# Two-layer conditioned transformer: attention, top-2 expert MLP, then a dense MLP

A Trainium2 kernel in raw Bass, and a series of changes to it. Each change is traced through the code, then its result is given.

The sync, vector, scalar and tensor engines walk the same stage list SCHED, which is unrolled in Python. S_AT and T_AT number the PSUM bank fills, so s_full and t_full announce a filled bank and s_free and t_free return it. The tensor engine does the projections, transposes, scores and weighted sums. The scalar engine evacuates T_BANKS and computes exponentials and GELU, while the vector engine does norms, maxima, splits and residuals. The sync engine moves q, k and the row maxima into Qs and Ks and loads later weights, and the gpsimd engine prepares split weight stacks; semaphores order everything across engines.

## The inputs

The reference program's inputs, by name, type and shape:

~~~text
x: float32 [2, 512, 144]
cond_1152: float32 [2, 144]
L0_cond_w_adaln: float32 [144, 864]
L0_cond_b_adaln: float32 [864]
L0_cond_w_qkv: float32 [144, 432]
L0_cond_b_qkv: float32 [432]
L0_cond_w_proj: float32 [144, 144]
L0_cond_b_proj: float32 [144]
L0_cond_w_gate: float32 [144, 4]
L0_cond_w1: float32 [4, 144, 576]
L0_cond_b1: float32 [4, 576]
L0_cond_w2: float32 [4, 576, 144]
L0_cond_b2: float32 [4, 144]
L1_cond_w_qkv: float32 [144, 432]
L1_cond_b_qkv: float32 [432]
L1_cond_w_proj: float32 [144, 144]
L1_cond_b_proj: float32 [144]
L1_cond_w_fc1: float32 [144, 576]
L1_cond_b_fc1: float32 [576]
L1_cond_w_fc2: float32 [576, 144]
L1_cond_b_fc2: float32 [144]
L1_cond_w_ada: float32 [144, 864]
L1_cond_b_ada: float32 [864]
~~~

## The kernel

This version passes the check below. Parts that the changes do not touch are left out, as marked.

~~~python
from contextlib import ExitStack
import concourse.bass as bass
from concourse import mybir
F32 = mybir.dt.float32
BF16 = mybir.dt.bfloat16
I32 = mybir.dt.int32
ALU = mybir.AluOpType
ACT = mybir.ActivationFunctionType
AX = mybir.AxisListType
P = 128
B, N, C = 2, 512, 144
NT = N // P
NH, HD = 16, 9
CR = C - P
E, HID = 4, 4 * C
CH = E * HID // P
E2 = E // 2
CHH = CH // 2
CH1 = -(-HID // P)
L = 2
EPS = 1e-6
SCALE = HD ** -0.5
PARTS = 3
PAIRS = PARTS * PARTS * HD
MROW = 96
MPARTS = 2
SROWS = MROW + MPARTS
G = 4
HG = NH // G
UNIT_LEAD = 7
OW = 32
STACK = {0: ((0, 2), (16, 1), (32, 0)), 1: ((49, 1), (65, 0)), 2: ((82, 0),)}
BIAS_ROWS = (48, 81, 98)
ROWS = 99
MASK1, MASK2 = 49, 82
WCOLS = {}
_at = 0
for _name, _n in (("qkv0", 3 * C), ("proj0", C), ("gate", E), ("w1", E * HID),
                  ("qkv1", 3 * C), ("proj1", C), ("fc1", HID)):
    WCOLS[_name] = (_at, _n)
    _at += _n
WN = _at
def schedule():
    s = [("ada", 0, 0), ("lnstat",), ("ln", 0, 0), ("ada", 0, 1), ("ada", 0, 2), ("turn", 0, 0, "a"), ("ln", 0, 1),
         ("qkv", 0, 0), ("turn", 0, 1, "a"), ("qkv", 0, 1)]
    for u in range(UNIT_LEAD):
        s += [("max", 0, u)] + ([("ada", 1, u)] if u < 3 else [])
    for l in range(L):
        n0 = B * l
        after = {(4, 3): [("osplit", l, 0)], (5, 0): [("turn", l, 0, "a")], (5, 1): [("proj", l, 0), ("ln", l, 2)],
                 (6, 3): [("turn", l, 0, "b")]}
        if l == 0:
            after[7, 0] = [("gate", 0)]
        else:
            after[0, 2] = [("turn", l, 1, "a")]
            after[0, 3] = [("qkv", l, 1)]
        for g in range(B * HG):
            for k in range(NT):
                s += [("slot", n0, g, k)] + after.get((g, k), [])
        s += [("tail", n0, 0)]
        if l == 0:
            s += [("fc1", 0, 0, 0, 5), ("tail", n0, 1), ("tail", n0, 2), ("osplit", l, 1), ("fc1", 0, 0, 5, CHH),
                  ("turn", l, 1, "a"), ("fc2", 0, 0, 0), ("proj", l, 1), ("ln", l, 3), ("fc2", 0, 0, 1),
                  ("fc1", 0, 1, 0, CHH), ("turn", l, 1, "b"), ("fc2", 0, 1, 0), ("gate", 1), ("fc2", 0, 1, 1),
                  ("ln", 1, 0), ("fc1", 1, 0, 0, CHH), ("turn", 1, 0, "a"), ("fc2", 1, 0, 0), ("qkv", 1, 0),
                  ("fc2", 1, 0, 1)]
            s += [("fc1", 1, 1, 0, 6), ("max", B, 0), ("fc1", 1, 1, 6, CHH), ("max", B, 1), ("fc2", 1, 1, 0),
                  ("max", B, 2), ("max", B, 3), ("fc2", 1, 1, 1), ("ln", 1, 1), ("max", B, 4), ("max", B, 5),
                  ("max", B, 6)]
        else:
            s += [("mlp1", 0), ("tail", n0, 1), ("tail", n0, 2), ("osplit", l, 1), ("turn", l, 1, "a"),
                  ("proj", l, 1), ("ln", l, 3), ("mlp2", 0), ("turn", l, 1, "b"), ("mlp1", 1), ("mlp2", 1)]
    return s
SCHED = schedule()
def unit_of(stage):
    u = stage[2] if stage[0] == "max" else NT * stage[2] + stage[3] + UNIT_LEAD if stage[0] == "slot" else None
    return u if u is not None and u < B * NH else None
def turns_pair(stage):
    if stage[0] not in ("max", "slot"):
        return None
    u = stage[2] if stage[0] == "max" else NT * stage[2] + stage[3] + UNIT_LEAD
    return (NH * stage[1] + u) // 2 - 1 if u % 2 == 0 and 2 <= u <= B * NH else None
def finishes(stage):
    if stage[0] == "slot" and stage[2]:
        return stage[2] - 1, stage[3]
    if stage[0] == "tail":
        return B * HG - 1, stage[2]
    return None, None
def banks_used(stage):
    kind, s, t = stage[0], 0, 0
    if kind == "ada":
        t = B
    elif kind == "turn":
        t = 2
    elif kind == "qkv":
        t = 3 + NT // 2
    elif kind == "proj":
        s = NT // 2
    elif kind == "gate":
        s = 1
    elif kind == "fc1":
        t = stage[4] - stage[3]
    elif kind == "fc2":
        s = NT
    elif kind == "mlp1":
        t = CH1
    elif kind == "mlp2":
        s = NT
    if kind == "slot":
        t += G
    u = unit_of(stage)
    if u is not None:
        s += NT
    if turns_pair(stage) is not None:
        t += 1
    if finishes(stage)[1] == 2:
        s += 1
    return s, t
S_AT, T_AT = [0], [0]
# ... lines 120 to 123 left out
WHERE = {}
for _i, _stage in enumerate(SCHED):
    WHERE[_stage] = _i
PAIR_STAGE = [i for i, stage in enumerate(SCHED) if turns_pair(stage) is not None]
def pair_turned(pair):
    return T_AT[PAIR_STAGE[pair] + 1]
def tile_used(i):
    _, l, b, buf = SCHED[i]
    if buf == "b":
        return max(j for j, s in enumerate(SCHED)
                   if j > i and (s[:2] == ("fc1", b) if l == 0 else s == ("mlp1", b)))
    return min(j for j, s in enumerate(SCHED) if j > i and s[0] in ("qkv", "proj"))
BACK_STAGE = [i for i, stage in enumerate(SCHED) if finishes(stage)[1] == 2]
def turned_back(gn):
    return S_AT[BACK_STAGE[gn] + 1]
def scores_ended(n):
    n0, b = n - n % B, n % B
    return T_AT[WHERE[("slot", n0, HG * (b + 1) - 1, NT - 1)]] + G
def hidden_parts(e):
    lo, parts = (e % E2) * HID, []
    while lo < (e % E2 + 1) * HID:
        hi = min((lo // P + 1) * P, (e % E2 + 1) * HID)
        parts.append((lo // P, lo % P, lo % P + hi - lo))
        lo = hi
    return parts
def build(nc, t, out):
    ctx = ExitStack()
    with ctx:
        def sb(name, shape, dt=F32):
            return ctx.enter_context(nc.sbuf_tensor(name, shape, dt))
        def sem(name):
            return ctx.enter_context(nc.semaphore(name))
        banks = [ctx.enter_context(nc.psum_tensor(f"bank{i}", [P, 512], F32)) for i in range(8)]
        S_BANKS, T_BANKS, O_BANKS = banks[0:3], banks[3:6], banks[6:8]
        NS, NTB = len(S_BANKS), len(T_BANKS)
        qk_dram = nc.dram_tensor("qk_parts", (B * L, 2, PARTS, HD * NH, N), BF16, kind="Internal").ap()
        ident = sb("ident", [P, P])
        identb = sb("identb", [P, P], BF16)
        ones = sb("ones", [P, P])
        mask1 = sb("mask1", [P, 1])
        mask2 = sb("mask2", [P, 1])
        before = sb("before", [P, E, E])
        wqkv = [sb(f"wqkv{l}", [P, 3 * C]) for l in range(L)]
        wqk = [sb(f"wqk{l}", [P, 2 * C]) for l in range(L)]
        wqk_stk = [sb(f"wqk_stk{l}", [ROWS, 2 * C], BF16) for l in range(L)]
        wproj = [sb(f"wproj{l}", [P, C]) for l in range(L)]
# ... lines 170 to 216 left out
        lg = sb("lg", [P, NT, E])
        cmp = sb("cmp", [P, 2, NT, E, E])
        rank = sb("rank", [P, NT, E])
        gmax = sb("gmax", [P, NT])
        gex = sb("gex", [P, NT, E])
        gsum = sb("gsum", [P, NT])
        cw = [sb(f"cw{b}", [P, NT, E]) for b in range(B)]
        y = sb("y", [P, NT, C])
        attn = sb("attn", [P, NT, C])
        ld_x = [sem(f"ld_x{b}") for b in range(B)]
        ld_c = sem("ld_c")
        ld_ada = [sem(f"ld_ada{l}") for l in range(L)]
        ld_qkv = sem("ld_qkv")
        ld_raw = [sem("ld_raw0"), sem("ld_raw1")]
        ld_w = sem("ld_w")
        c_ready = sem("c_ready")
        buf_ready = sem("buf_ready")
        s_full, s_free = sem("s_full"), sem("s_free")
        t_full, t_free = sem("t_full"), sem("t_free")
        silu_exp = sem("silu_exp")
        silu_done = sem("silu_done")
        w_split = sem("w_split")
        w_ready = sem("w_ready")
        pool_step = sem("pool_step")
        nat_ready = sem("nat_ready")
        qk_split = sem("qk_split")
        qk_out = [sem(f"qk_out{n}") for n in range(B * L)]
        qk_in = [sem(f"qk_in{n}") for n in range(B * L)]
        m_first = sem("m_first")
        m_split = sem("m_split")
        m_in = [sem(f"m_in{i}") for i in range(4)]
        p_used = sem("p_used")
        o_copied = sem("o_copied")
        x_ready = sem("x_ready")
        logit_ready = sem("logit_ready")
        gate_exp = sem("gate_exp")
        cw_ready = sem("cw_ready")
        dve_step = sem("dve_step")
        stored = sem("stored")
        block = ctx.enter_context(nc.Block())
        @block.sync
        def _(sp):
            def row(v):
                return v.rearrange("(a n) -> a n", a=1)
            names = (("L0_cond_w_adaln", "L0_cond_b_adaln"), ("L1_cond_w_ada", "L1_cond_b_ada"))
            for b in range(B):
                sp.dma_start(x[:, b], t["x"][b].rearrange("(t p) c -> p t c", p=P)).then_inc(ld_x[b], 16)
            for l, (w, bias) in enumerate(names):
                sp.dma_start(wada[l], t[w][0:P]).then_inc(ld_ada[l], 16)
                sp.dma_start(wadar[l][0:CR], t[w][P:C]).then_inc(ld_ada[l], 16)
                sp.dma_start(wadar[l][CR:CR + 1], row(t[bias])).then_inc(ld_ada[l], 16)
                if l == 0:
                    sp.dma_start(wqkv[0][:, :], t["L0_cond_w_qkv"][0:P]).then_inc(ld_qkv, 16)
            def load_weights():
                sp.wait_ge(t_full, T_AT[WHERE[("ada", 1, 2)] + 1])
                sp.dma_start(wproj[0][:, :], t["L0_cond_w_proj"][0:P]).then_inc(ld_w, 16)
                sp.dma_start(wgate[:, :], t["L0_cond_w_gate"][0:P]).then_inc(ld_w, 16)
                sp.dma_start(w1[:, :].rearrange("c (e h) -> c e h", e=E),
                             t["L0_cond_w1"][:, 0:P, :].rearrange("e c h -> c e h")).then_inc(ld_w, 16)
                w2f = t["L0_cond_w2"].rearrange("e h c -> (e h) c")
                sp.dma_start(w2[:, :].rearrange("p (k c) -> p k c", c=C),
                             w2f.rearrange("(k p) c -> p k c", p=P)).then_inc(ld_w, 16)
                sp.dma_start(wqkv[1][:, :], t["L1_cond_w_qkv"][0:P]).then_inc(ld_w, 16)
                sp.dma_start(wproj[1][:, :], t["L1_cond_w_proj"][0:P]).then_inc(ld_w, 16)
                sp.dma_start(wfc1[:, :], t["L1_cond_w_fc1"][0:P]).then_inc(ld_w, 16)
                full = HID // P
                sp.dma_start(wfc2[:, 0:full, :],
                             t["L1_cond_w_fc2"][0:full * P].rearrange("(k p) c -> p k c", p=P)).then_inc(ld_w, 16)
                sp.dma_start(wfc2[0:HID - full * P, full, :], t["L1_cond_w_fc2"][full * P:HID]).then_inc(ld_w, 16)
                sp.dma_start(b2bc[:, :, :], t["L0_cond_b2"].partition_broadcast(P)).then_inc(ld_w, 16)
                sp.dma_start(bfc2[:, :], t["L1_cond_b_fc2"].partition_broadcast(P)).then_inc(ld_w, 16)
            for i, stage in enumerate(SCHED):
                if stage[0] == "qkv":
# ... lines 290 to 293 left out
                    for c, w, r, rows, lo in ((0, 0, 0, main, 0), (1, 1, 0, main, 0),
                                              (2, 0, 0, NH, main), (2, 1, NH, NH, main)):
                        sp.wait_ge(qk_split, 3 * n + c + 1)
                        sp.dma_start(parts[w, :, lo:lo + rows, :].rearrange("i r n -> r i n"),
                                     qkp[n][r:r + rows, c, :, :]).then_inc(qk_out[n], 16)
                    sp.wait_ge(qk_out[n], 4 * 16)
                    if n < B:
                        sp.wait_ge(buf_ready, n + 1)
                    else:
                        sp.wait_ge(t_full, scores_ended(n - B))
                    src = parts[1].rearrange("j (d h) n -> (j d) (h n)", h=NH)
                    sp.dma_start(Ks[b][0:PAIRS, :, :],
                                 src.unsqueeze(0).to_broadcast([PARTS, PARTS * HD, NH * N])).then_inc(qk_in[n], 16)
                    for i_ in range(PARTS):
                        r = HD * PARTS * i_
                        src = parts[0, i_].rearrange("(d h) n -> d (h n)", h=NH)
                        sp.dma_start(Qs[b][r:r + HD * PARTS, :, :],
                                     src.unsqueeze(0).to_broadcast([PARTS, HD, NH * N])).then_inc(qk_in[n], 16)
                if stage == ("ada", 1, 2):
                    load_weights()
                pair = turns_pair(stage)
                if pair is not None:
                    n, h = 2 * pair // NH, 2 * pair % NH
                    sp.wait_ge(t_free, T_AT[i + 1])
                    if n < B:
                        sp.wait_ge(buf_ready, n + 1)
                    else:
                        sp.wait_ge(t_full, scores_ended(n - B))
                    sp.dma_start(Qs[n % B][MROW:SROWS, h:h + 2, :], mT[:, pair % 2, :]).then_inc(m_in[pair % 4], 16)
        @block.gpsimd
        def _(pool):
            G_ = nc.gpsimd
            sources = {"qkv0": ("L0_cond_w_qkv", "L0_cond_b_qkv"), "proj0": ("L0_cond_w_proj", "L0_cond_b_proj"),
                       "gate": ("L0_cond_w_gate", None), "w1": ("L0_cond_w1", "L0_cond_b1"),
                       "qkv1": ("L1_cond_w_qkv", "L1_cond_b_qkv"), "proj1": ("L1_cond_w_proj", "L1_cond_b_proj"),
                       "fc1": ("L1_cond_w_fc1", "L1_cond_b_fc1")}
            def load_raw(name):
                done = ld_raw[name != "qkv0"]
                w, bias = sources[name]
                a, n = WCOLS[name]
                for rows in STACK.values():
                    lo, k = rows[0][0], len(rows)
                    if name == "w1":
                        for e in range(E):
                            src = t[w][e, P:C, :].unsqueeze(0).to_broadcast([k, CR, HID])
                            pool.dma_start(wraw[lo:lo + k * CR, a + e * HID:a + (e + 1) * HID], src).then_inc(done, 16)
                    else:
                        src = t[w][P:C, :].unsqueeze(0).to_broadcast([k, CR, n])
                        pool.dma_start(wraw[lo:lo + k * CR, a:a + n], src).then_inc(done, 16)
                for r in BIAS_ROWS:
                    if bias is not None:
                        src = t[bias].rearrange("e h -> (e h)") if name == "w1" else t[bias]
                        pool.dma_start(wraw[r:r + 1, a:a + n], src.rearrange("(o n) -> o n", o=1)).then_inc(done, 16)
            step = [0]
            def link(ins):
                step[0] += 1
                ins.then_inc(pool_step, 1)
                pool.wait_ge(pool_step, step[0])
            def split_weights(a, n):
                raw, stk = wraw[:, a:a + n], wstk[:, a:a + n]
                link(G_.tensor_copy(stk, raw))
                link(G_.tensor_scalar(stk, stk, mask1[0:ROWS, 0:1], 0.0, ALU.mult, ALU.add))
                link(G_.tensor_tensor(raw, raw, stk, ALU.add))
                link(G_.tensor_copy(stk, raw))
                link(G_.tensor_scalar(stk, stk, mask2[0:ROWS, 0:1], 0.0, ALU.mult, ALU.add))
                return G_.tensor_tensor(stk, raw, stk, ALU.add)
# ... lines 360 to 394 left out
        def _(dve):
            V = nc.vector
            step = [0]
            def link(ins):
                step[0] += 1
                ins.then_inc(dve_step, 1)
                dve.wait_ge(dve_step, step[0])
            def take(at):
                dve.wait_ge(s_full, at + 1)
                return S_BANKS[at % NS]
            turn_stages = [i for i, stage in enumerate(SCHED) if stage[0] == "turn"]
            prepared = [0]
            def natural_free():
                if prepared[0]:
                    dve.wait_ge(t_full, T_AT[turn_stages[prepared[0] - 1] + 1])
                prepared[0] += 1
            def split_stack(src):
                col = {part: [r for rows in STACK.values() for r, q in rows if q == part] for part in range(PARTS)}
                at = {part: [stN[:, :, r:r + CR] for r in rows] for part, rows in col.items()}
                yield V.tensor_copy(at[0][0], src)
                V.tensor_copy(at[0][1], at[0][0])
                V.tensor_copy(at[0][2], at[0][0])
                yield V.tensor_tensor(rest[:, :, :], src, at[0][0], ALU.subtract)
                yield V.tensor_copy(at[1][0], rest[:, :, :])
                yield V.tensor_copy(at[1][1], at[1][0])
                V.tensor_tensor(at[2][0], rest[:, :, :], at[1][0], ALU.subtract).then_inc(nat_ready, 1)
            def heads_innermost(l):
                a = WCOLS[f"qkv{l}"][0]
                for src, dst in ((wqkv[l][:, :], wqk[l][:, :]), (wstk[:, a:a + 3 * C], wqk_stk[l][:, :])):
                    for w in range(2):
                        ins = V.tensor_copy(dst[:, w * P:(w + 1) * P].rearrange("p (d h) -> p d h", h=NH),
                                      src[:, w * C:(w + 1) * C].rearrange("p (h d) -> p d h", d=HD)[:, 0:HD - 1, :])
                    ins = V.tensor_copy(dst[:, 2 * P:2 * C], src[:, HD - 1:2 * C:HD])
                ins.then_inc(w_ready, 1)
            def norm_stats(bs):
                for b in range(B)[bs]:
                    for k in range(NT):
                        ins = V.bn_stats(stats[:, b, k, :], x[:, b, k, :])
                yield ins
                for b in range(B)[bs]:
                    for k in range(NT):
                        ins = V.bn_aggr(mv[:, b, k, :], stats[:, b, k, :])
                yield ins
                yield V.tensor_scalar(var[:, bs, :], mv[:, bs, :, 1], EPS, None, ALU.add)
                r, bits = rs[:, bs, :], rs[:, bs, :].bitcast(I32)
                yield V.tensor_single_scalar(bits, var[:, bs, :].bitcast(I32), 1, ALU.arith_shift_right)
                yield V.tensor_scalar(bits, bits, -1.0, float(0x5F3759DF), ALU.mult, ALU.add)
                for _ in range(3):
                    yield V.tensor_tensor(nw[:, bs, 0, :], r, r, ALU.mult)
                    yield V.scalar_tensor_tensor(nw[:, bs, 1, :], nw[:, bs, 0, :], -0.5, var[:, bs, :],
                                                 ALU.mult, ALU.mult)
                    yield V.scalar_tensor_tensor(r, nw[:, bs, 1, :], 1.5, r, ALU.add, ALU.mult)
            def norm_apply(l, b, shift, scale):
                natural_free()
                for k in range(NT):
                    ins = V.scalar_tensor_tensor(hN[:, k, :], x[:, b, k, :], mv[:, b, k, 0:1], mod[l][:, b, scale, :],
                                                 ALU.subtract, ALU.mult)
                yield ins
                for k in range(NT):
                    ins = V.scalar_tensor_tensor(hN[:, k, :], hN[:, k, :], rs[:, b, k:k + 1], mod[l][:, b, shift, :],
                                                 ALU.mult, ALU.add)
                yield ins
                yield from split_stack(hN[:, :, P:C])
            waiting = []
            def advance():
                while waiting:
                    gen, last = waiting[0]
                    if last is not None:
                        dve.wait_ge(dve_step, last)
                    ins = next(gen, None)
                    if ins is not None:
                        step[0] += 1
                        ins.then_inc(dve_step, 1)
                        waiting[0] = (gen, step[0])
                        return
                    waiting.pop(0)
            def finish():
                while waiting:
                    advance()
            def run(gen):
                finish()
                waiting.append((gen, None))
                finish()
            def split_max_first(pair, s_at):
                if pair >= 2:
                    dve.wait_ge(t_full, pair_turned(pair - 2))
                dve.wait_ge(s_free, s_at)
                V.tensor_copy(mpart[:, pair % 2, 0, :], nmax[:, pair % 2, :]).then_inc(m_first, 1)
            def split_max_second(pair):
                dve.wait_ge(m_first, pair + 1)
                V.tensor_tensor(mpart[:, pair % 2, 1, :], nmax[:, pair % 2, :], mpart[:, pair % 2, 0, :],
                                ALU.subtract).then_inc(m_split, 1)
            def gate_rows(l, b, gate, tiles):
                return mod[l][:, b, gate, :].unsqueeze(1).to_broadcast([P, tiles, C])
# ... lines 489 to 492 left out
            for i, stage in enumerate(SCHED):
                kind, s_at = stage[0], S_AT[i]
                if kind == "ada":
                    if stage[1:] == (0, 0):
                        dve.wait_ge(silu_exp, 2)
                        V.tensor_scalar(ex[:, :], ex[:, :], 1.0, None, ALU.add)
                        link(V.tensor_scalar(exr[:, :], exr[:, :], 1.0, None, ALU.add))
# ... lines 500 to 502 left out
                        link(V.tensor_tensor(cTr[:, :], cTr[:, :], exr[:, :], ALU.mult))
                        for b in range(B):
                            V.tensor_scalar(siluB[:, b, :], ones[:, :], cT[:, b:b + 1], None, ALU.mult)
                            ins = V.tensor_scalar(siluBr[0:CR, b, :], ones[0:CR, :], cTr[:, b:b + 1], None, ALU.mult)
                        ins.then_inc(silu_done, 1)
                elif kind == "lnstat":
                    for b in range(B):
                        dve.wait_ge(ld_x[b], 16)
                    run(norm_stats(slice(0, B)))
                elif kind == "ln":
                    _, l, which = stage
                    b = which % B
                    if l == 0 and which < B:
                        dve.wait_ge(t_free, T_AT[WHERE[("ada", 0, 0)] + 1])
                    else:
                        if l == 0:
                            dve.wait_ge(t_free, T_AT[WHERE[("ada", 0, 2)] + 1])
                        waiting.append((norm_stats(slice(b, b + 1)), None))
                    waiting.append((norm_apply(l, b, 3 * (which // B), 3 * (which // B) + 1), None))
                elif kind == "turn":
                    finish()
                    if prepared[0] == 1:
                        dve.wait_ge(ld_qkv, 16)
                        dve.wait_ge(w_split, 1)
                        heads_innermost(0)
                elif kind == "qkv":
                    _, l, b = stage
                    n = B * l + b
                    finish()
                    f, q = qkf[n], qkp[n]
                    made = [0] * 3
                    for part in range(PARTS):
                        for c, rows in ((0, P), (1, P), (2, 2 * NH)):
                            if part == 0:
                                dve.wait_ge(t_free, T_AT[i] + c + 1)
                                ins = V.tensor_tensor(f[0:rows, c, :], f[0:rows, c, :], q[0:rows, c, 0, :], ALU.subtract)
                            else:
                                dve.wait_ge(dve_step, made[c])
                                if part == 1:
                                    ins = V.tensor_copy(q[0:rows, c, 1, :], f[0:rows, c, :])
# ... lines 543 to 547 left out
                            ins.then_inc(dve_step, 1)
                            made[c] = step[0]
                elif kind == "osplit":
                    _, l, b = stage
                    finish()
                    natural_free()
                    run(split_stack(oN[b][:, :, P:C]))
                elif kind == "proj":
                    _, l, b = stage
                    for k in range(NT // 2):
                        bank = take(s_at + k)
                        V.tensor_tensor(attn[:, 2 * k:2 * k + 2, :], bank[:, 0:2 * C].rearrange("p (t c) -> p t c", t=2),
                                        gate_rows(l, b, 2, 2), ALU.mult).then_inc(s_free, 1)
                    dve.wait_ge(s_free, s_at + NT // 2)
                    link(V.tensor_tensor(x[:, b], x[:, b], attn[:, :, :], ALU.add))
                elif kind == "gate":
                    b = stage[1]
                    bank = take(s_at)
                    V.tensor_copy(lg[:, :, :], bank[:, 0:NT * E].rearrange("p (t e) -> p t e", e=E)).then_inc(s_free, 1)
                    dve.wait_ge(s_free, s_at + 1)
                    me = lg[:, :, :].unsqueeze(3).to_broadcast([P, NT, E, E])
                    other = lg[:, :, :].unsqueeze(2).to_broadcast([P, NT, E, E])
# ... lines 570 to 577 left out
                    link(V.tensor_reduce(rank[:, :, :], cmp[:, 0], AX.X, ALU.add))
                    dve.wait_ge(gate_exp, b + 1)
                    link(V.scalar_tensor_tensor(gex[:, :, :], rank[:, :, :], 2.0, gex[:, :, :], ALU.is_lt, ALU.mult))
                    link(V.tensor_reduce(gsum[:, :], gex[:, :, :], AX.X, ALU.add))
# ... lines 582 to 584 left out
                elif stage == ("fc1", 0, 1, 0, CHH):
                    dve.wait_ge(ld_w, 16 * 11)
                    dve.wait_ge(w_split, 4)
                    heads_innermost(1)
                elif kind == "fc2":
# ... lines 590 to 642 left out
                if k == 2:
# ... lines 644 to 648 left out
                    V.tensor_tensor(dst, o[:, :, :, 0:HD], rec[:, :, :].unsqueeze(3).to_broadcast([P, NT, G, HD]),
                                    ALU.mult).then_inc(s_free, 1)
                    dve.wait_ge(s_free, at + 1)
        @block.scalar
        def _(act):
            A = nc.scalar
            last_use = {}
            def take(at):
                act.wait_ge(t_full, at + 1)
                return T_BANKS[at % NTB]
            act.dma_start(cT[:, :], t["cond_1152"][:, 0:P].rearrange("b c -> c b"),
                          allow_slow_non_contiguous=True).then_inc(ld_c, 16)
            act.dma_start(cTr[:, :], t["cond_1152"][:, P:C].rearrange("b c -> c b"),
                          allow_slow_non_contiguous=True).then_inc(ld_c, 16)
            for i, stage in enumerate(SCHED):
                kind, t_at = stage[0], T_AT[i]
                if kind == "ada":
                    _, l, part = stage
                    if stage[1:] == (0, 0):
                        act.wait_ge(ld_c, 32)
                        A.activation(ex[:, :], cT[:, :], ACT.Exp, scale=-1.0).then_inc(silu_exp, 1)
                        A.activation(exr[:, :], cTr[:, :], ACT.Exp, scale=-1.0).then_inc(silu_exp, 1)
                    for b in range(B):
                        bank = take(t_at + b)
                        for r in range(2):
                            ins = A.activation(mod[l][:, b, 2 * part + r, :], bank[:, r * C:(r + 1) * C], ACT.Copy,
                                               bias=1.0 if 2 * part + r in (1, 4) else 0.0)
                        ins.then_inc(t_free, 1)
                elif kind == "turn":
                    _, l, b, buf = stage
                    key = buf if buf == "a" else (buf, b)
                    if key in last_use:
                        j = last_use[key]
                        if SCHED[j][0] == "proj":
                            act.wait_ge(s_full, S_AT[j + 1])
                        else:
                            act.wait_ge(t_full, T_AT[j + 1])
                    last_use[key] = tile_used(i)
                    bank = take(t_at)
                    A.activation(hT[buf][b][:, :], bank[:, :], ACT.Copy).then_inc(t_free, 1)
                    bank = take(t_at + 1)
                    A.activation(hS[buf][b][:, :], bank[0:ROWS, 0:N // 2].bitcast(BF16), ACT.Copy).then_inc(t_free, 1)
                elif kind == "qkv":
                    _, l, b = stage
                    n = B * l + b
                    if n:
                        act.wait_ge(qk_out[n - 1], 4 * 16)
                    if n == B:
                        act.wait_ge(p_used, NT * B * HG)
                    if n == B + 1:
                        act.wait_ge(s_full, S_AT[WHERE[("fc2", 1, 1, 1)] + 1])
                    for c, rows in ((0, P), (1, P), (2, 2 * NH)):
                        bank = take(t_at + c)
                        A.activation(qkf[n][0:rows, c, :], bank[0:rows, :], ACT.Copy)
                        A.activation(qkp[n][0:rows, c, 0, :], bank[0:rows, :], ACT.Copy).then_inc(t_free, 1)
                    if n < B:
                        act.wait_ge(buf_ready, n + 1)
                    else:
                        act.wait_ge(p_used, NT * HG * (n - 1))
# ... lines 708 to 712 left out
                elif kind == "gate":
                    b = stage[1]
                    act.wait_ge(logit_ready, b + 1)
                    if b:
                        act.wait_ge(cw_ready, b)
                    A.activation(gex[:, :, :], lg[:, :, :], ACT.Exp).then_inc(gate_exp, 1)
                elif kind in ("fc1", "mlp1"):
                    lo, hi = stage[3:5] if kind == "fc1" else (0, CH1)
                    prev = [j for j in range(i) if SCHED[j][0] in ("fc2", "mlp2")]
                    if prev and lo == 0:
                        act.wait_ge(s_full, S_AT[prev[-1] + 1])
                    if stage == ("mlp1", 0):
                        act.wait_ge(qk_out[B * L - 1], 4 * 16)
                    if kind == "fc1" and stage[1:] == (0, 0, 0, 5):
                        act.wait_ge(w_split, 4)
                    for c in range(lo, hi):
                        rows = P if kind == "fc1" else min(P, HID - c * P)
                        bank = take(t_at + c - lo)
                        A.activation(hmid[0:rows, c, :], bank[0:rows, :], ACT.Gelu_apprx_tanh).then_inc(t_free, 1)
                if kind == "slot":
                    _, n0, g, k = stage
                    done = NT * (HG * n0 + g) + k
                    if g == 0 and k == 0:
                        act.wait_ge(qk_out[1 if n0 == 0 else B], 4 * 16)
                    for j in range(G):
                        bank = take(t_at + j)
                        if done >= 2 and j == 0:
                            act.wait_ge(p_used, done - 1)
                        A.activation(probs[:, k % 2, j, :], bank[:, :], ACT.Exp, scale=SCALE).then_inc(t_free, 1)
                pair = turns_pair(stage)
                if pair is not None:
                    if pair >= 2:
                        act.wait_ge(m_in[(pair - 2) % 4], 16 * ((pair - 2) // 4 + 1))
                    bank = take(T_AT[i + 1] - 1)
                    A.activation(mT[:, pair % 2, :], bank[0:MPARTS * 2 * NT, 0:P // 2].bitcast(BF16), ACT.Copy)\
                        .then_inc(t_free, 1)
                g, k = finishes(stage)
                if k == 1:
                    gn = HG * stage[1] + g
                    act.wait_ge(p_used, NT * (gn + 1))
                    if gn >= 2:
                        act.wait_ge(s_full, turned_back(gn - 2))
                    A.activation(oT[:, gn % 2, :], O_BANKS[gn % 2][:, :], ACT.Copy).then_inc(o_copied, 1)
            for b in range(B):
                act.wait_ge(x_ready, b + 1)
                act.dma_start(out[b].rearrange("(t p) c -> p t c", p=P), x[:, b]).then_inc(stored, 16)
            act.wait_ge(stored, 16 * B)
        @block.tensor
        def _(pe):
            M = nc.tensor
            turns = [0]
            from_attention = set()
            def fill_s(at):
                if at >= NS:
                    pe.wait_ge(s_free, at - NS + 1)
                return S_BANKS[at % NS]
            def fill_t(at):
                if at >= NTB:
                    pe.wait_ge(t_free, at - NTB + 1)
                return T_BANKS[at % NTB]
            def stacked(name, lo, hi):
                a, _ = WCOLS[name]
                return wstk[:, a + lo:a + hi]
            def second(n0, g, k):
                gn = HG * n0 + g
                b, h0 = g // HG, G * (g % HG)
                if k == 0 and gn >= 2:
                    pe.wait_ge(o_copied, gn - 1)
                pe.wait_ge(t_free, T_AT[WHERE[("slot", n0, g, k)]] + G)
                for j in range(G):
                    ins = M.matmul(O_BANKS[gn % 2][OW * j:OW * (j + 1), :], Va[b][:, k, h0 + j, :],
                                   probs[:, k % 2, j, :], start=(k == 0), stop=(k == NT - 1), skip_group_check=True)
                ins.then_inc(p_used, 1)
            for i, stage in enumerate(SCHED):
                kind, s_at, t_at = stage[0], S_AT[i], T_AT[i]
                if kind == "ada":
                    _, l, part = stage
                    pe.wait_ge(silu_done, 1)
                    pe.wait_ge(ld_ada[l], 48)
                    cols = slice(2 * C * part, 2 * C * (part + 1))
                    for b in range(B):
                        bank = fill_t(t_at + b)
                        M.matmul(bank[:, 0:2 * C], siluB[:, b, :], wada[l][:, cols], start=True, stop=False)
                        M.matmul(bank[:, 0:2 * C], siluBr[:, b, :], wadar[l][:, cols], start=False, stop=True)\
                            .then_inc(t_full, 1)
                elif kind == "turn":
                    _, l, b, buf = stage
                    turns[0] += 1
                    if turns[0] == 1:
                        pe.wait_ge(c_ready, 1)
                    pe.wait_ge(nat_ready, turns[0])
                    src = oN[b] if (l, b, buf) in from_attention else hN
                    from_attention.add((l, b, "a"))
                    bank = fill_t(t_at)
                    for k in range(NT):
                        ins = M.transpose(bank[:, k * P:(k + 1) * P], src[:, k, 0:P], ident[:, :])
                    ins.then_inc(t_full, 1)
                    view = fill_t(t_at + 1)[0:ROWS, 0:N // 2].bitcast(BF16)
                    for k in range(NT):
                        ins = M.transpose(view[:, k * P:(k + 1) * P], stN[:, k, 0:ROWS], identb[:, :])
                    ins.then_inc(t_full, 1)
                elif kind == "qkv":
                    _, l, b = stage
                    h, s = hT["a"][b], hS["a"][b]
                    pe.wait_ge(t_free, t_at)
                    pe.wait_ge(w_ready, 1 + l)
                    pe.wait_ge(*((ld_qkv, 16) if l == 0 else (ld_w, 16 * 11)))
                    name = f"qkv{l}"
                    for c, lo, cols in ((0, 0, P), (1, P, P), (2, 2 * P, 2 * NH)):
                        bank = fill_t(t_at + c)
                        M.matmul(bank[0:cols, :], wqk[l][:, lo:lo + cols], h[:, :], start=True, stop=False)
                        M.matmul(bank[0:cols, :], wqk_stk[l][:, lo:lo + cols], s[:, :],
                                 start=False, stop=True).then_inc(t_full, 1)
                    for k2 in range(NT // 2):
                        bank = fill_t(t_at + 3 + k2)
# ... lines 828 to 859 left out
                elif kind in ("fc1", "mlp1"):
# ... lines 861 to 866 left out
                    for c in range(first, last):
# ... lines 868 to 871 left out
                        M.matmul(bank[0:rows, :], stacked(name, lo, lo + rows), s[:, :], start=False, stop=True)\
                            .then_inc(t_full, 1)
                elif kind in ("fc2", "mlp2"):
                    b = stage[1]
                    made = max(j for j in range(i) if SCHED[j][0] == ("fc1" if kind == "fc2" else "mlp1"))
                    pe.wait_ge(t_free, T_AT[made + 1])
                    for e in [stage[3]] if kind == "fc2" else [0]:
                        for k in range(NT):
# ... lines 880 to 890 left out
                                ins = M.matmul(bank[:, 0:C], hmid[lo:hi, c, k * P:(k + 1) * P], w,
                                               start=(c == parts[0][0]), stop=(c == parts[-1][0]))
                            ins.then_inc(s_full, 1)
                u = unit_of(stage)
                for k4 in range(NT):
                    if u is not None:
                        n, h_ = stage[1] + u // NH, u % NH
                        b = n % B
                        if k4 == 0 and h_ == 0:
                            pe.wait_ge(qk_in[n], 16 * (1 + PARTS))
                        bank = fill_s(s_at + k4)
                        M.matmul(bank[:, :], Qs[b][0:MROW, h_, k4 * P:(k4 + 1) * P], Ks[b][0:MROW, h_, :],
                                 start=True, stop=True).then_inc(s_full, 1)
                    if kind == "slot":
                        _, n0, g, k = stage
                        b, h0 = g // HG, G * (g % HG)
                        if k == 0 and k4 % 2 == 0:
                            pair = (NH * n0 + G * g + k4) // 2
                            pe.wait_ge(m_in[pair % 4], 16 * (pair // 4 + 1))
                        bank = fill_t(t_at + k4)
                        M.matmul(bank[:, :], Ks[b][0:SROWS, h0 + k4, k * P:(k + 1) * P], Qs[b][0:SROWS, h0 + k4, :],
                                 start=True, stop=True).then_inc(t_full, 1)
                if kind == "slot" and (g or k):
                    second(n0, *((g, k - 1) if k else (g - 1, NT - 1)))
# ... lines 915 to 917 left out
                if pair is not None:
                    pe.wait_ge(m_split, pair + 1)
                    view = fill_t(T_AT[i + 1] - 1)[0:MPARTS * 2 * NT, 0:P // 2].bitcast(BF16)
                    M.transpose(view, mpart[:, pair % 2, :, :].rearrange("p i k -> p (i k)"), identb[:, :])\
                        .then_inc(t_full, 1)
                g, k = finishes(stage)
                if k == 2:
                    gn = HG * stage[1] + g
                    pe.wait_ge(o_copied, gn + 1)
                    bank = fill_s(S_AT[i + 1] - 1)
                    for q in range(NT):
                        ins = M.transpose(bank[:, q * P:(q + 1) * P], oT[:, gn % 2, q * P:(q + 1) * P], ident[:, :])
                    ins.then_inc(s_full, 1)
def kernel(**inputs):
# ... lines 932 to 937 left out
    for name, value in inputs.items():
        a = _np.ascontiguousarray(value)
        arrays[f"in_{name}_dram"] = a
        args[name] = nc.dram_tensor(f"in_{name}_dram", a.shape, _mybir.dt.from_np(a.dtype),
                                    kind="ExternalInput").ap()
    out = nc.dram_tensor("out_0_dram", (B, N, C), F32, kind="ExternalOutput").ap()
# ... lines 944 to 947 left out
~~~

## The check

Each version is built for the chip and then run in the instruction-level simulator with its race detector on. The run must end, and the outputs must be finite and agree with the reference within bounds. A version can fail by a data race (a PSUM bank conflict among them), a semaphore race, a deadlock, NaN or inf, wrong values, a read of memory that it has not written, or a refusal by the build. The simulator fills memory that was never written with NaN and refuses most reads of bytes that still belong to an earlier tile.

## Change 1, to the kernel above

~~~diff
--- before.py
+++ after.py
@@ -41,10 +41,10 @@
     _at += _n
 WN = _at
 def schedule():
-    s = [("ada", 0, 0), ("lnstat",), ("ln", 0, 0), ("ada", 0, 1), ("ada", 0, 2), ("turn", 0, 0, "a"), ("ln", 0, 1),
-         ("qkv", 0, 0), ("turn", 0, 1, "a"), ("qkv", 0, 1)]
-    for u in range(UNIT_LEAD):
-        s += [("max", 0, u)] + ([("ada", 1, u)] if u < 3 else [])
+    s = [("ada", 0, 0), ("lnstat",), ("ln", 0, 0), ("turn", 0, 0, "a"), ("qkv", 0, 0)]
+    s += [("ln", 0, 1), ("turn", 0, 1, "a"), ("qkv", 0, 1)]
+    s += [("ada", 0, 1), ("ada", 0, 2), ("ada", 1, 0), ("ada", 1, 1), ("ada", 1, 2)]
+    s += [("max", 0, u) for u in range(UNIT_LEAD)]
     for l in range(L):
         n0 = B * l
         after = {(4, 3): [("osplit", l, 0)], (5, 0): [("turn", l, 0, "a")], (5, 1): [("proj", l, 0), ("ln", l, 2)],
@@ -157,6 +157,7 @@
         S_BANKS, T_BANKS, O_BANKS = banks[0:3], banks[3:6], banks[6:8]
         NS, NTB = len(S_BANKS), len(T_BANKS)
         qk_dram = nc.dram_tensor("qk_parts", (B * L, 2, PARTS, HD * NH, N), BF16, kind="Internal").ap()
+        m_dram = nc.dram_tensor("maxima", (B * L * NH // 2, MPARTS, 2 * NT, P), BF16, kind="Internal").ap()
         ident = sb("ident", [P, P])
         identb = sb("identb", [P, P], BF16)
         ones = sb("ones", [P, P])
@@ -244,6 +245,7 @@
         qk_in = [sem(f"qk_in{n}") for n in range(B * L)]
         m_first = sem("m_first")
         m_split = sem("m_split")
+        m_out = sem("m_out")
         m_in = [sem(f"m_in{i}") for i in range(4)]
         p_used = sem("p_used")
         o_copied = sem("o_copied")
@@ -301,25 +303,27 @@
                         sp.wait_ge(buf_ready, n + 1)
                     else:
                         sp.wait_ge(t_full, scores_ended(n - B))
-                    src = parts[1].rearrange("j (d h) n -> (j d) (h n)", h=NH)
-                    sp.dma_start(Ks[b][0:PAIRS, :, :],
-                                 src.unsqueeze(0).to_broadcast([PARTS, PARTS * HD, NH * N])).then_inc(qk_in[n], 16)
                     for i_ in range(PARTS):
                         r = HD * PARTS * i_
-                        src = parts[0, i_].rearrange("(d h) n -> d (h n)", h=NH)
-                        sp.dma_start(Qs[b][r:r + HD * PARTS, :, :],
-                                     src.unsqueeze(0).to_broadcast([PARTS, HD, NH * N])).then_inc(qk_in[n], 16)
-                if stage == ("ada", 1, 2):
+                        sp.dma_start(Ks[b][r:r + HD * PARTS, :, :],
+                                     parts[1].rearrange("j (d h) n -> (j d) h n", h=NH)).then_inc(qk_in[n], 16)
+                        for j in range(PARTS):
+                            sp.dma_start(Qs[b][r + HD * j:r + HD * (j + 1), :, :],
+                                         parts[0, i_].rearrange("(d h) n -> d h n", h=NH)).then_inc(qk_in[n], 16)
+                if stage == ("max", 0, 1):
                     load_weights()
                 pair = turns_pair(stage)
                 if pair is not None:
                     n, h = 2 * pair // NH, 2 * pair % NH
                     sp.wait_ge(t_free, T_AT[i + 1])
+                    sp.dma_start(m_dram[pair].rearrange("i k q -> (i k) q"), mT[:, pair % 2, :]).then_inc(m_out, 16)
+                    sp.wait_ge(m_out, 16 * (pair + 1))
                     if n < B:
                         sp.wait_ge(buf_ready, n + 1)
                     else:
                         sp.wait_ge(t_full, scores_ended(n - B))
-                    sp.dma_start(Qs[n % B][MROW:SROWS, h:h + 2, :], mT[:, pair % 2, :]).then_inc(m_in[pair % 4], 16)
+                    sp.dma_start(Qs[n % B][MROW:SROWS, h:h + 2, :].rearrange("i h n -> i (h n)"),
+                                 m_dram[pair].rearrange("i k q -> i (k q)")).then_inc(m_in[pair % 4], 16)
         @block.gpsimd
         def _(pool):
             G_ = nc.gpsimd
@@ -509,6 +513,9 @@
                     for b in range(B):
                         dve.wait_ge(ld_x[b], 16)
                     run(norm_stats(slice(0, B)))
+                    dve.wait_ge(ld_qkv, 16)
+                    dve.wait_ge(w_split, 1)
+                    heads_innermost(0)
                 elif kind == "ln":
                     _, l, which = stage
                     b = which % B
@@ -516,19 +523,14 @@
                         dve.wait_ge(t_free, T_AT[WHERE[("ada", 0, 0)] + 1])
                     else:
                         if l == 0:
-                            dve.wait_ge(t_free, T_AT[WHERE[("ada", 0, 2)] + 1])
+                            dve.wait_ge(t_free, T_AT[WHERE[("ada", 1, 2)] + 1])
                         waiting.append((norm_stats(slice(b, b + 1)), None))
                     waiting.append((norm_apply(l, b, 3 * (which // B), 3 * (which // B) + 1), None))
                 elif kind == "turn":
                     finish()
-                    if prepared[0] == 1:
-                        dve.wait_ge(ld_qkv, 16)
-                        dve.wait_ge(w_split, 1)
-                        heads_innermost(0)
                 elif kind == "qkv":
                     _, l, b = stage
                     n = B * l + b
-                    finish()
                     f, q = qkf[n], qkp[n]
                     made = [0] * 3
                     for part in range(PARTS):
@@ -742,7 +744,7 @@
                 pair = turns_pair(stage)
                 if pair is not None:
                     if pair >= 2:
-                        act.wait_ge(m_in[(pair - 2) % 4], 16 * ((pair - 2) // 4 + 1))
+                        act.wait_ge(m_out, 16 * (pair - 1))
                     bank = take(T_AT[i + 1] - 1)
                     A.activation(mT[:, pair % 2, :], bank[0:MPARTS * 2 * NT, 0:P // 2].bitcast(BF16), ACT.Copy)\
                         .then_inc(t_free, 1)
@@ -897,7 +899,7 @@
                         n, h_ = stage[1] + u // NH, u % NH
                         b = n % B
                         if k4 == 0 and h_ == 0:
-                            pe.wait_ge(qk_in[n], 16 * (1 + PARTS))
+                            pe.wait_ge(qk_in[n], 16 * 12)
                         bank = fill_s(s_at + k4)
                         M.matmul(bank[:, :], Qs[b][0:MROW, h_, k4 * P:(k4 + 1) * P], Ks[b][0:MROW, h_, :],
                                  start=True, stop=True).then_inc(s_full, 1)
~~~

This reorders the opening stages, sends the maxima through m_dram, splits the broadcast loads of Ks and Qs into separate transfers, and moves heads_innermost(0) to lnstat. Two things are to be checked: whether the m_out wait on the scalar engine covers the last read of the mT half it overwrites, and whether 16 * 12 on qk_in[n] equals what the transfers into Ks[b] and Qs[b] add.

The scalar engine writes pair p into `mT[:, pair % 2, :]`. The reader of that half is now the store into m_dram[pair], which adds 16 to m_out. After each store the sync engine runs `sp.wait_ge(m_out, 16 * (pair + 1))`, so stores finish one by one and a count of 16 * (p - 1) means pairs 0 to p - 2 are stored. Pair p - 2 is the previous user of the half, so the rewrite is ordered. The load into Qs reads m_dram, after that same wait. Pair p + 4 raises the same m_in as pair p, but the tensor engine transposes pair p + 4 after its own m_in wait for pair p.

Each of the three i_ passes issues one Ks transfer and three Qs transfers, 12 in all, and 12 * 16 is the awaited total. Ks blocks start at rows 0, 27 and 54; Qs blocks take nine rows at r + 9j. Both fill rows 0 to 80, which is PAIRS. The full total is reached only when all twelve have landed.

heads_innermost(0) keeps its ld_qkv and w_split waits at lnstat. Each qkv follows its turn with no ln between, so finish() in turn has already emptied `waiting`.

Verdict: it passes the check.

Result: the version passed the check.

## Change 2, on top of change 1

~~~diff
--- before.py
+++ after.py
@@ -744,7 +744,7 @@
                 pair = turns_pair(stage)
                 if pair is not None:
                     if pair >= 2:
-                        act.wait_ge(m_out, 16 * (pair - 1))
+                        act.wait_ge(m_in[(pair - 2) % 4], 16 * ((pair - 2) // 4 + 1))
                     bank = take(T_AT[i + 1] - 1)
                     A.activation(mT[:, pair % 2, :], bank[0:MPARTS * 2 * NT, 0:P // 2].bitcast(BF16), ACT.Copy)\
                         .then_inc(t_free, 1)
@@ -899,7 +899,7 @@
                         n, h_ = stage[1] + u // NH, u % NH
                         b = n % B
                         if k4 == 0 and h_ == 0:
-                            pe.wait_ge(qk_in[n], 16 * 12)
+                            pe.wait_ge(qk_in[n], 16 * (1 + PARTS))
                         bank = fill_s(s_at + k4)
                         M.matmul(bank[:, :], Qs[b][0:MROW, h_, k4 * P:(k4 + 1) * P], Ks[b][0:MROW, h_, :],
                                  start=True, stop=True).then_inc(s_full, 1)
~~~

This makes the scalar engine wait on m_in instead of m_out before rewriting mT, and sets the tensor engine's qk_in[n] threshold to 16 * (1 + PARTS). Two things are to be checked: whether the m_in count implies that the store from the same mT half to m_dram has finished, and whether the qk_in[n] threshold is reached only once every transfer into Ks[b] and Qs[b] has landed.

For one pair the sync engine stores mT to m_dram, waits for 16 * (pair + 1) on m_out, and only then issues the load that adds 16 to m_in[pair % 4]. The scalar engine waits for 16 * ((pair - 2) // 4 + 1) on m_in[(pair - 2) % 4], which is the load of pair p - 2. That load was issued after the store had completed, so this count implies the mT half is free. The first place holds.

qk_in[n] receives 16 from one Ks and three Qs transfers in each of three i_ passes, 192 in total. The tensor engine now waits for 16 * (1 + PARTS) = 64, a third of it. Four transfers' worth of increments satisfies it: the first four, or others.

The Trainium skill, DMA: Bandwidth & Descriptors, says completion does not follow issue order and that a partial count does not tell which bytes have landed. If the i_ = 0 pass lands first, rows 27 to 80 of Ks[0] and Qs[0] can still be in flight when the matmul reads rows 0 to 95. The wait on qk_in[0] has no single meaning, so it races.

Verdict: it fails with a semaphore race.

Result: the version failed with a semaphore race.

~~~text
SemaphoreRace: PE (I-3118) waits for semaphore $126 qk_in0 >= 64, which can be met by SP (I-71) (incremented it to 16), SP (I-72) (incremented it to 32), SP (I-73) (incremented it to 48), SP (I-74) (incremented it to 64) and also by SP (I-79) (incremented it to 144), SP (I-80) (incremented it to 160), SP (I-81) (incremented it to 176), SP (I-82) (incremented it to 192): on hardware the wait may pass after either.
~~~

## Change 3, to the kernel above

~~~diff
--- before.py
+++ after.py
@@ -42,9 +42,8 @@
 WN = _at
 def schedule():
     s = [("ada", 0, 0), ("lnstat",), ("ln", 0, 0), ("ada", 0, 1), ("ada", 0, 2), ("turn", 0, 0, "a"), ("ln", 0, 1),
-         ("qkv", 0, 0), ("turn", 0, 1, "a"), ("qkv", 0, 1)]
-    for u in range(UNIT_LEAD):
-        s += [("max", 0, u)] + ([("ada", 1, u)] if u < 3 else [])
+         ("qkv", 0, 0), ("turn", 0, 1, "a"), ("qkv", 0, 1), ("ada", 1, 0), ("ada", 1, 1), ("ada", 1, 2)]
+    s += [("max", 0, u) for u in range(UNIT_LEAD)]
     for l in range(L):
         n0 = B * l
         after = {(4, 3): [("osplit", l, 0)], (5, 0): [("turn", l, 0, "a")], (5, 1): [("proj", l, 0), ("ln", l, 2)],
@@ -89,7 +88,7 @@
 def banks_used(stage):
     kind, s, t = stage[0], 0, 0
     if kind == "ada":
-        t = B
+        t = B if stage[1:] == (0, 0) else 1
     elif kind == "turn":
         t = 2
     elif kind == "qkv":
@@ -157,6 +156,7 @@
         S_BANKS, T_BANKS, O_BANKS = banks[0:3], banks[3:6], banks[6:8]
         NS, NTB = len(S_BANKS), len(T_BANKS)
         qk_dram = nc.dram_tensor("qk_parts", (B * L, 2, PARTS, HD * NH, N), BF16, kind="Internal").ap()
+        mod_dram = nc.dram_tensor("modulation", (L, 3, B, 2, C), F32, kind="Internal").ap()
         ident = sb("ident", [P, P])
         identb = sb("identb", [P, P], BF16)
         ones = sb("ones", [P, P])
@@ -223,6 +223,9 @@
         cw = [sb(f"cw{b}", [P, NT, E]) for b in range(B)]
         y = sb("y", [P, NT, C])
         attn = sb("attn", [P, NT, C])
+        mod_row = {(l, part): place[0:B, 2 * half:2 * half + 2, :]
+                   for l, part, place, half in ((0, 1, y, 0), (0, 2, y, 1), (1, 0, attn, 0), (1, 1, attn, 1),
+                                                (1, 2, oN[1], 0))}
         ld_x = [sem(f"ld_x{b}") for b in range(B)]
         ld_c = sem("ld_c")
         ld_ada = [sem(f"ld_ada{l}") for l in range(L)]
@@ -235,6 +238,8 @@
         t_full, t_free = sem("t_full"), sem("t_free")
         silu_exp = sem("silu_exp")
         silu_done = sem("silu_done")
+        mod_out = sem("mod_out")
+        mod_in = [[sem(f"mod_in{l}{part}") for part in range(3)] for l in range(L)]
         w_split = sem("w_split")
         w_ready = sem("w_ready")
         pool_step = sem("pool_step")
@@ -268,7 +273,9 @@
                 if l == 0:
                     sp.dma_start(wqkv[0][:, :], t["L0_cond_w_qkv"][0:P]).then_inc(ld_qkv, 16)
             def load_weights():
-                sp.wait_ge(t_full, T_AT[WHERE[("ada", 1, 2)] + 1])
+                for l in range(L):
+                    for part in range(l == 0, 3):
+                        sp.wait_ge(mod_in[l][part], 16)
                 sp.dma_start(wproj[0][:, :], t["L0_cond_w_proj"][0:P]).then_inc(ld_w, 16)
                 sp.dma_start(wgate[:, :], t["L0_cond_w_gate"][0:P]).then_inc(ld_w, 16)
                 sp.dma_start(w1[:, :].rearrange("c (e h) -> c e h", e=E),
@@ -309,6 +316,13 @@
                         src = parts[0, i_].rearrange("(d h) n -> d (h n)", h=NH)
                         sp.dma_start(Qs[b][r:r + HD * PARTS, :, :],
                                      src.unsqueeze(0).to_broadcast([PARTS, HD, NH * N])).then_inc(qk_in[n], 16)
+                if stage[0] == "ada" and stage[1:] != (0, 0):
+                    _, l, part = stage
+                    sp.wait_ge(t_free, T_AT[i + 1])
+                    sp.dma_start(mod_dram[l, part], mod_row[l, part]).then_inc(mod_out, 16)
+                    sp.wait_ge(mod_out, 16 * (3 * l + part))
+                    sp.dma_start(mod[l][:, :, 2 * part:2 * part + 2, :],
+                                 mod_dram[l, part].partition_broadcast(P)).then_inc(mod_in[l][part], 16)
                 if stage == ("ada", 1, 2):
                     load_weights()
                 pair = turns_pair(stage)
@@ -554,6 +568,7 @@
                     run(split_stack(oN[b][:, :, P:C]))
                 elif kind == "proj":
                     _, l, b = stage
+                    dve.wait_ge(mod_in[l][1], 16)
                     for k in range(NT // 2):
                         bank = take(s_at + k)
                         V.tensor_tensor(attn[:, 2 * k:2 * k + 2, :], bank[:, 0:2 * C].rearrange("p (t c) -> p t c", t=2),
@@ -668,11 +683,15 @@
                         act.wait_ge(ld_c, 32)
                         A.activation(ex[:, :], cT[:, :], ACT.Exp, scale=-1.0).then_inc(silu_exp, 1)
                         A.activation(exr[:, :], cTr[:, :], ACT.Exp, scale=-1.0).then_inc(silu_exp, 1)
-                    for b in range(B):
-                        bank = take(t_at + b)
+                    for j in range(B if stage[1:] == (0, 0) else 1):
+                        bank = take(t_at + j)
                         for r in range(2):
-                            ins = A.activation(mod[l][:, b, 2 * part + r, :], bank[:, r * C:(r + 1) * C], ACT.Copy,
-                                               bias=1.0 if 2 * part + r in (1, 4) else 0.0)
+                            bias = 1.0 if 2 * part + r in (1, 4) else 0.0
+                            cols = slice(r * C, (r + 1) * C)
+                            if stage[1:] == (0, 0):
+                                ins = A.activation(mod[0][:, j, r, :], bank[:, cols], ACT.Copy, bias=bias)
+                            else:
+                                ins = A.activation(mod_row[l, part][:, r, :], bank[0:B, cols], ACT.Copy, bias=bias)
                         ins.then_inc(t_free, 1)
                 elif kind == "turn":
                     _, l, b, buf = stage
@@ -790,10 +809,13 @@
                     pe.wait_ge(silu_done, 1)
                     pe.wait_ge(ld_ada[l], 48)
                     cols = slice(2 * C * part, 2 * C * (part + 1))
-                    for b in range(B):
-                        bank = fill_t(t_at + b)
-                        M.matmul(bank[:, 0:2 * C], siluB[:, b, :], wada[l][:, cols], start=True, stop=False)
-                        M.matmul(bank[:, 0:2 * C], siluBr[:, b, :], wadar[l][:, cols], start=False, stop=True)\
+                    outs = [(P, siluB[:, b, :], siluBr[:, b, :]) for b in range(B)]
+                    if stage[1:] != (0, 0):
+                        outs = [(B, siluB[:, :, 0], siluBr[:, :, 0])]
+                    for j, (rows, main, others) in enumerate(outs):
+                        bank = fill_t(t_at + j)
+                        M.matmul(bank[0:rows, 0:2 * C], main, wada[l][:, cols], start=True, stop=False)
+                        M.matmul(bank[0:rows, 0:2 * C], others, wadar[l][:, cols], start=False, stop=True)\
                             .then_inc(t_full, 1)
                 elif kind == "turn":
                     _, l, b, buf = stage
~~~

This computes every modulation part but the first as B rows in scratch parts of y, attn and oN[1], then broadcasts them into mod through mod_dram, with layer 1's parts before the max stages. Two things are to be checked: whether every vector read of mod is ordered after the mod_in transfer that fills it, and whether y, attn and oN[1] stay untouched until their rows are stored.

ln stages 0 and 1 of layer 0 read indices 0 and 1 of mod[0], which the scalar engine writes in ("ada", 0, 0) before the awaited t_free count. All other parts arrive by transfer. load_weights, at ("ada", 1, 2), waits for 16 on all five mod_in before the sync engine sends any pair, pair 0 being due at ("max", 0, 2). The tensor engine awaits m_in[0] in slot (0, 0), and its later matmuls raise s_full. The proj stage at slot (5, 1) waits on s_full in `take`, so its index 2 and the later ln reads of indices 3 and 4, and all of layer 1, follow all five transfers.

The rows of the five parts occupy both halves of y, both halves of attn and one half of oN[1], without overlap. Each store follows `sp.wait_ge(t_free, T_AT[i + 1])`, and mod_out is awaited at 16, 32, 48, 64 and 80. All this precedes the first pair transfer. attn is overwritten in proj, and batch 1's attention output finishes from slot (5, 2) on; both are behind slot (0, 0) by the same m_in chain, as are the expert stages. The rows are stored by then.

Verdict: it passes the check.

Result: the version passed the check.

## Change 4, on top of change 3

~~~diff
--- before.py
+++ after.py
@@ -42,8 +42,9 @@
 WN = _at
 def schedule():
     s = [("ada", 0, 0), ("lnstat",), ("ln", 0, 0), ("ada", 0, 1), ("ada", 0, 2), ("turn", 0, 0, "a"), ("ln", 0, 1),
-         ("qkv", 0, 0), ("turn", 0, 1, "a"), ("qkv", 0, 1), ("ada", 1, 0), ("ada", 1, 1), ("ada", 1, 2)]
-    s += [("max", 0, u) for u in range(UNIT_LEAD)]
+         ("qkv", 0, 0), ("turn", 0, 1, "a"), ("qkv", 0, 1)]
+    for u in range(UNIT_LEAD):
+        s += [("max", 0, u)] + ([("ada", 1, u)] if u < 3 else [])
     for l in range(L):
         n0 = B * l
         after = {(4, 3): [("osplit", l, 0)], (5, 0): [("turn", l, 0, "a")], (5, 1): [("proj", l, 0), ("ln", l, 2)],
@@ -529,8 +530,9 @@
                     if l == 0 and which < B:
                         dve.wait_ge(t_free, T_AT[WHERE[("ada", 0, 0)] + 1])
                     else:
-                        if l == 0:
-                            dve.wait_ge(t_free, T_AT[WHERE[("ada", 0, 2)] + 1])
+                        for part in range(3):
+                            if l or part:
+                                dve.wait_ge(mod_in[l][part], 16)
                         waiting.append((norm_stats(slice(b, b + 1)), None))
                     waiting.append((norm_apply(l, b, 3 * (which // B), 3 * (which // B) + 1), None))
                 elif kind == "turn":
~~~

This puts layer 1's ada stages back between the first max stages and makes the later ln stages wait on mod_in instead of a t_free count. Two things are to be checked: whether the mod_in semaphores awaited cover every part of mod[l] that norm_apply reads, and whether the sync engine can finish the mod_dram transfers and load_weights between the maxima transfers without a circular wait.

Layer 0's ln stages 2 and 3 read indices 3 and 4, which lie in parts 1 and 2; the loop waits for exactly those, since `if l or part:` drops part 0. In layer 1 the stages read indices 0 and 1 in part 0, or 3 and 4 in parts 1 and 2, and all three are awaited. Each mod_in[l][part] belongs to one transfer, so 16 means that transfer has landed. Index 2 in proj lies in part 1, behind `dve.wait_ge(mod_in[l][1], 16)`.

T fills now run 18 for ("ada", 1, 0), 19 for ("ada", 1, 1), 20 for pair 0 and 21 for ("ada", 1, 2). The sync engine awaits t_free 19, 20, 21 and 22 in that order. The scalar engine copies pair 0 without waiting on m_in, since that wait starts at pair 2, and the tensor engine first awaits m_in in slot (0, 0). So t_free reaches 22 with no later sync work. mod_out is then awaited at 80, and load_weights waits on transfers already issued. Pair 1 follows at ("max", 0, 4), before slot (0, 0) needs it at k4 = 2. No circle closes.

Verdict: it passes the check.

Result: the version passed the check.

## Change 5, to the kernel above

~~~diff
--- before.py
+++ after.py
@@ -516,7 +516,7 @@
                         dve.wait_ge(t_free, T_AT[WHERE[("ada", 0, 0)] + 1])
                     else:
                         if l == 0:
-                            dve.wait_ge(t_free, T_AT[WHERE[("ada", 0, 2)] + 1])
+                            dve.wait_ge(t_free, T_AT[WHERE[("ada", 1, 2)] + 1])
                         waiting.append((norm_stats(slice(b, b + 1)), None))
                     waiting.append((norm_apply(l, b, 3 * (which // B), 3 * (which // B) + 1), None))
                 elif kind == "turn":
~~~

This raises the t_free count that layer 0's second-half ln stages wait for, from the end of ("ada", 0, 2) to the end of ("ada", 1, 2). Two things are to be checked: whether the scalar engine reaches that count without needing vector work queued behind the wait, and whether the count still implies that the parts of mod[0] read by norm_apply are written.

T fills number 2 for each ada stage, 2 for a turn, 5 for a qkv and 1 for a pair transpose. The count after ("ada", 0, 2) is 6, and after ("ada", 1, 2) it is 27. Pairs 1 and 2 take fills 27 and 28, so slot (0, 0) starts at fill 29, and `fill_t` makes the tensor engine await t_free 29 - 3 + 1 = 27 there. ("ln", 0, 2) stands after proj at slot (5, 1), where the vector engine has already waited on s_full for matmuls issued behind that slot. t_free is therefore at 27 or more when the raised wait is reached, and no vector work behind it is needed. ("ln", 0, 3) comes later still.

norm_apply reads indices 3 and 4 of mod[0], written by the scalar engine in fills 2 to 5. In an ada stage each t_free increment hangs on the second copy of its bank, and the Trainium skill, PSUM — Partial Sum Buffer, calls the ScalarE queue strict FIFO. Reaching 27 thus includes the six increments up to ("ada", 0, 2), so both parts are written before the read.

Verdict: it passes the check.

Result: the version passed the check.
